# Moving the T4 operand sum from the Vector engine to GpSimd for both halves, with an earlier place for the last down-adapter low split

A Trainium2 kernel in raw Bass, reviewed for correctness before it was run.

## The reference

~~~python
import numpy as np
import jax
import jax.numpy as jnp
def _softmax(x, axis=-1):
    return jax.nn.softmax(x, axis=axis)
def _gelu(x):
    return jax.nn.gelu(x, approximate=True)
def _silu(x):
    return jax.nn.silu(x)
def _sigmoid(x):
    return jax.nn.sigmoid(x)
def _layernorm(x, axis=-1, eps=1e-05):
    m = jnp.mean(x, axis=axis, keepdims=True)
    v = jnp.var(x, axis=axis, keepdims=True)
    return (x - m) / jnp.sqrt(v + eps)
def _scatter_add(tgt, idx, src, axis=0):
    return tgt.at[idx].add(src)
def _segment_sum(src, seg, n):
    return jax.ops.segment_sum(src, seg, n)
kernel_name = 'mk_cond_resid_d4_seqx_r4_663d24'
def setup_inputs(seed: int=0):
    np.random.seed(seed)
    _w = jnp.asarray
    def _rec_inputs():
        import jax
        import jax.numpy as jnp
        _rk = jax.random.key(seed)
        x = -0.000125 + 0.9999 * jax.random.normal(jax.random.fold_in(_rk, 1), (32, 64, 512), jnp.float32)
        _lenS = 64 - jax.random.randint(jax.random.fold_in(_rk, 7), (32,), 0, max(1, 64 // 4) + 1, jnp.int32)
        _lenS2 = 64 - jax.random.randint(jax.random.fold_in(_rk, 8), (32,), 0, max(1, 64 // 4) + 1, jnp.int32)
        itok_B_0_7 = jax.random.randint(jax.random.fold_in(_rk, 11), (32,), 0, 8, jnp.int32)
        fside_8xS_0 = -0.00162727 + 0.0609077 * jax.random.normal(jax.random.fold_in(_rk, 12), (8, 64), jnp.float32)
        itok_B_0_6 = jax.random.randint(jax.random.fold_in(_rk, 13), (32,), 0, 7, jnp.int32)
        itok_B_1_198 = jax.random.randint(jax.random.fold_in(_rk, 14), (32,), 1, 199, jnp.int32)
        return (x, itok_B_0_7, fside_8xS_0, itok_B_0_6, itok_B_1_198)
    x, itok_B_0_7, fside_8xS_0, itok_B_0_6, itok_B_1_198 = _rec_inputs()
    def _L0_cond_setup():
        import jax, jax.numpy as jnp
        import numpy as np
        B, C, T = (64, 64, 512)
        D, N = (64, 8)
        key = jax.random.key(seed)
        k_x, k_s, k_w, k_b = jax.random.split(key, 4)
        scale = 1.0 / np.sqrt(C)
        x = jax.random.normal(k_x, (B, C, T), dtype=jnp.float32)
        subjects = jax.random.randint(k_s, (B,), 0, N, dtype=jnp.int64)
        weights = jax.random.normal(k_w, (N, C, D), dtype=jnp.float32) * scale
        bias = jax.random.normal(k_b, (N, D), dtype=jnp.float32) * scale
        return {'x': x, 'subjects': subjects, 'weights': weights, 'bias': bias}
    _L0_cond_all = _L0_cond_setup()
    _L0_cond_in = {k: v for k, v in _L0_cond_all.items() if k in ('weights',)}
    del _L0_cond_all
    def _L1_cond_setup():
        import jax, jax.numpy as jnp
        import numpy as np
        def _lora_linear(x, W, A, B, adapter_indices):
            base = jnp.einsum('bsd,df->bsf', x, W)
            Ai = A[adapter_indices]
            Bi = B[adapter_indices]
            lora = jnp.einsum('bsr,brf->bsf', jnp.einsum('bsd,bdr->bsr', x, Ai), Bi)
            return base + lora
        key = jax.random.key(seed)
        ks = jax.random.split(key, 10)
        H, I, N, R = (512, 2048, 8, 16)
        B, S = (4, 512)
        std_h = 1.0 / np.sqrt(H)
        std_i = 1.0 / np.sqrt(I)
        x = jax.random.normal(ks[0], (B, S, H), dtype=jnp.float32)
        adapter_indices = jax.random.randint(ks[1], (B,), 0, N, dtype=jnp.int32)
        Wg = jax.random.normal(ks[2], (H, I), dtype=jnp.float32) * std_h
        Wu = jax.random.normal(ks[3], (H, I), dtype=jnp.float32) * std_h
        Wd = jax.random.normal(ks[4], (I, H), dtype=jnp.float32) * std_i
        Ag = jax.random.normal(ks[5], (N, H, R), dtype=jnp.float32) * std_h
        Bg = jnp.zeros((N, R, I), dtype=jnp.float32) + 0.01
        Au = jax.random.normal(ks[6], (N, H, R), dtype=jnp.float32) * std_h
        Bu = jnp.zeros((N, R, I), dtype=jnp.float32) + 0.01
        Ad = jax.random.normal(ks[7], (N, I, R), dtype=jnp.float32) * std_i
        Bd = jnp.zeros((N, R, H), dtype=jnp.float32) + 0.01
        return {'x': x, 'Wg': Wg, 'Wu': Wu, 'Wd': Wd, 'Ag': Ag, 'Bg': Bg, 'Au': Au, 'Bu': Bu, 'Ad': Ad, 'Bd': Bd, 'adapter_indices': adapter_indices}
    _L1_cond_all = _L1_cond_setup()
    _L1_cond_in = {k: v for k, v in _L1_cond_all.items() if k in ('Wg', 'Wu', 'Wd', 'Ag', 'Bg', 'Au', 'Bu', 'Ad', 'Bd')}
    del _L1_cond_all
    def _L2_cond_setup():
        import jax, jax.numpy as jnp
        import numpy as np
        B, T, D_IN, D_OUT = (16, 512, 512, 512)
        N_ADAPTERS, RANK = (8, 16)
        key = jax.random.key(seed)
        k_x, k_w, k_a, k_b, k_s, k_idx = jax.random.split(key, 6)
        x = jax.random.normal(k_x, (B, T, D_IN), dtype=jnp.float32)
        W = jax.random.normal(k_w, (D_OUT, D_IN), dtype=jnp.float32) * (1.0 / np.sqrt(D_IN))
        A = jax.random.normal(k_a, (N_ADAPTERS, RANK, D_IN), dtype=jnp.float32) * 0.02
        Bm = jax.random.normal(k_b, (N_ADAPTERS, D_OUT, RANK), dtype=jnp.float32) * 0.02
        scalings = jnp.ones((N_ADAPTERS,), dtype=jnp.float32)
        adapter_idx = jax.random.randint(k_idx, (B,), 0, N_ADAPTERS, dtype=jnp.int32)
        return {'x': x, 'W': W, 'A': A, 'Bm': Bm, 'scalings': scalings, 'adapter_idx': adapter_idx}
    _L2_cond_all = _L2_cond_setup()
    _L2_cond_in = {k: v for k, v in _L2_cond_all.items() if k in ('W', 'A', 'Bm', 'scalings')}
    del _L2_cond_all
    def _L3_cond_setup():
        import jax, jax.numpy as jnp
        import numpy as np
        B, C, T = (128, 64, 512)
        S, D = (200, 64)
        key = jax.random.key(seed)
        k1, k2, k3 = jax.random.split(key, 3)
        x = jax.random.normal(k1, (B, C, T), dtype=jnp.float32)
        conditions = jax.random.randint(k2, (B,), 0, S, dtype=jnp.int64)
        weights = jax.random.normal(k3, (S, C, D), dtype=jnp.float32) / jnp.sqrt(jnp.float32(C))
        return {'x': x, 'conditions': conditions, 'weights': weights}
    _L3_cond_all = _L3_cond_setup()
    _L3_cond_in = {k: v for k, v in _L3_cond_all.items() if k in ('weights',)}
    del _L3_cond_all
    return {'x': x, 'itok_B_0_7': itok_B_0_7, 'fside_8xS_0': fside_8xS_0, 'itok_B_0_6': itok_B_0_6, 'itok_B_1_198': itok_B_1_198, 'L0_cond_weights': _L0_cond_in['weights'], 'L1_cond_Wg': _L1_cond_in['Wg'], 'L1_cond_Wu': _L1_cond_in['Wu'], 'L1_cond_Wd': _L1_cond_in['Wd'], 'L1_cond_Ag': _L1_cond_in['Ag'], 'L1_cond_Bg': _L1_cond_in['Bg'], 'L1_cond_Au': _L1_cond_in['Au'], 'L1_cond_Bu': _L1_cond_in['Bu'], 'L1_cond_Ad': _L1_cond_in['Ad'], 'L1_cond_Bd': _L1_cond_in['Bd'], 'L2_cond_W': _L2_cond_in['W'], 'L2_cond_A': _L2_cond_in['A'], 'L2_cond_Bm': _L2_cond_in['Bm'], 'L2_cond_scalings': _L2_cond_in['scalings'], 'L3_cond_weights': _L3_cond_in['weights']}
def reference(x, itok_B_0_7, fside_8xS_0, itok_B_0_6, itok_B_1_198, L0_cond_weights, L1_cond_Wg, L1_cond_Wu, L1_cond_Wd, L1_cond_Ag, L1_cond_Bg, L1_cond_Au, L1_cond_Bu, L1_cond_Ad, L1_cond_Bd, L2_cond_W, L2_cond_A, L2_cond_Bm, L2_cond_scalings, L3_cond_weights):
    import jax
    import jax.numpy as jnp
    def _L0_cond_ref(x, subjects, weights, bias):
        import jax, jax.numpy as jnp
        import numpy as np
        B, C, T = (64, 64, 512)
        D, N = (64, 8)
        w = weights[subjects]
        b = bias[subjects]
        out = jnp.einsum('bct,bcd->bdt', x, w)
        out = out + b[:, :, None]
        return out
    def _L1_cond_ref(x, Wg, Wu, Wd, Ag, Bg, Au, Bu, Ad, Bd, adapter_indices):
        import jax, jax.numpy as jnp
        import numpy as np
        def _lora_linear(x, W, A, B, adapter_indices):
            base = jnp.einsum('bsd,df->bsf', x, W)
            Ai = A[adapter_indices]
            Bi = B[adapter_indices]
            lora = jnp.einsum('bsr,brf->bsf', jnp.einsum('bsd,bdr->bsr', x, Ai), Bi)
            return base + lora
        gate = _lora_linear(x, Wg, Ag, Bg, adapter_indices)
        up = _lora_linear(x, Wu, Au, Bu, adapter_indices)
        h = jax.nn.silu(gate) * up
        return _lora_linear(h, Wd, Ad, Bd, adapter_indices)
    def _L2_cond_ref(x, W, A, Bm, scalings, adapter_idx):
        import jax, jax.numpy as jnp
        import numpy as np
        B, T, D_IN, D_OUT = (16, 512, 512, 512)
        N_ADAPTERS, RANK = (8, 16)
        H = jnp.einsum('btd,od->bto', x, W)
        A_b = A[adapter_idx]
        B_b = Bm[adapter_idx]
        s_b = scalings[adapter_idx]
        xa = jnp.einsum('btd,brd->btr', x, A_b)
        delta = jnp.einsum('btr,bor->bto', xa, B_b)
        delta = jax.lax.stop_gradient(delta * s_b[:, None, None])
        return H + delta
    def _L3_cond_ref(x, conditions, weights):
        import jax, jax.numpy as jnp
        import numpy as np
        B, C, T = (128, 64, 512)
        S, D = (200, 64)
        w = weights[conditions]
        return jnp.einsum('bct,bcd->bdt', x, w)
    x = x + _L0_cond_ref(x, itok_B_0_7, L0_cond_weights, fside_8xS_0)
    x = x + _L1_cond_ref(x, L1_cond_Wg, L1_cond_Wu, L1_cond_Wd, L1_cond_Ag, L1_cond_Bg, L1_cond_Au, L1_cond_Bu, L1_cond_Ad, L1_cond_Bd, itok_B_0_7)
    x = x + _L2_cond_ref(x, L2_cond_W, L2_cond_A, L2_cond_Bm, L2_cond_scalings, itok_B_0_6)
    x = x + _L3_cond_ref(x, itok_B_1_198, L3_cond_weights)
    return x
_drawn_inputs = setup_inputs
def setup_inputs(seed=0):
    import zlib
    import numpy as np
    out = dict(_drawn_inputs(seed))
    spreads = {'L1_cond_Bg': (0.009999999776482582, 0.2),
     'L1_cond_Bu': (0.009999999776482582, 0.2),
     'L1_cond_Bd': (0.009999999776482582, 0.2),
     'L2_cond_scalings': (1.0, 0.2)}
    factors = {}
    for name, (base, spread) in spreads.items():
        noise = np.random.default_rng([zlib.crc32(name.encode()), seed]).standard_normal(out[name].shape)
        drawn = base * np.exp(spread * noise) if base else spread * noise
        out[name] = jnp.asarray(drawn.astype(out[name].dtype))
    for name, factor in factors.items():
        out[name] = (out[name] * factor).astype(out[name].dtype)
    return out
~~~

## The kernel before

This version passed the check below.

Parts that the change does not touch are left out, as marked.

~~~python
import concourse.bass as bass
from concourse import mybir
from contextlib import ExitStack
def conditioned_residual_stack(nc, x, idx_a, bias0, idx_b, idx_c, w0, wg, wu, wd, ag, bg, au, bu, ad, bd,
                               w2, a2, b2, scal2, w3, out):
    f32, r32, i32 = mybir.dt.float32, mybir.dt.float32r, mybir.dt.int32
    u32 = mybir.dt.uint32
    ALU = mybir.AluOpType
    ACT = mybir.ActivationFunctionType
    X = mybir.AxisListType.X
    SAMPLES, POS, FEAT = x.shape
    HIDDEN = wg.shape[1]
    ADAPTERS, _, RANK = ag.shape
    P = 128
    PAIRS = SAMPLES // 2
    QUADS = SAMPLES // 4
    HALVES = 2
    HP = PAIRS // HALVES
    HQ = QUADS // HALVES
    QT = 2 * P
    HT = HP * P
    KT = FEAT // P
    FT = HIDDEN // P
    UNITS = FT // 2
    ALL = HALVES * UNITS
    DS = 4
    HALF = DS * RANK
    SLOTS = ADAPTERS * RANK
    DUOS = QUADS
    BROWS = 40
# ... lines 31 to 35 left out
    x1park = nc.dram_tensor("x1park", (P, KT, HT), f32).ap()
    x2park = nc.dram_tensor("x2park", (P, KT, HT), f32).ap()
    btab = [[nc.dram_tensor(f"b{w}tab{i}", (2 * P, 256), f32).ap() for i in range(HIDDEN // 256)] for w in "gu"]
    b2tab = nc.dram_tensor("b2tab", (2 * P, FEAT), f32).ap()
    PR = 2 * RANK
    PROWS = 3 * PR
    B2UNIT = 12
    PASSES = 3
    ctx = ExitStack()
    with ctx:
        def sb(name, shape, dt=f32):
            return ctx.enter_context(nc.sbuf_tensor(name, shape, dt))
        def sem(name):
            return ctx.enter_context(nc.semaphore(name))
        banks = ctx.enter_context(nc.psum_tensor("bank", [P, 8, 512], f32))
# ... lines 51 to 55 left out
        G, U = 0, 1
        XC = sb("XC", [P, 7, 2, 2, 512], r32)
        XA = sb("XA", [P, KT, HT])
        XB = sb("XB", [P, KT, HT])
        WC = sb("WC", [P, 2, 7, 2, 2, P], r32)
        RW = sb("RW", [P, 2, KT, QT])
        SC = sb("SC", [P, 4, QT])
        RD = sb("RD", [P, 2, FEAT])
        wds = sb("wds", [P, 2, 2, FEAT], r32)
        BL = sb("BL", [P, 3, PASSES, QT], r32)
        UT = sb("UT", [P, 2, 2, PASSES, QT], r32)
# ... lines 67 to 109 left out
        XIN = 4
# ... lines 111 to 129 left out
        RS = (0, 3, 2, 1)
# ... lines 131 to 136 left out
        MOVES = ((slice(0, 3, 2), 2, 0), (slice(4, 7, 2), 2, 1), (slice(8, 11), 3, 0), (slice(11, 13), 2, 1))
# ... lines 138 to 150 left out
        XF = [XA, XB]
# ... lines 152 to 155 left out
        XO = [[B11, T2, B21, T3, T1, B22, T4], [B11, B21, T3, T2, B22, T1, T4]]
        def filled(h, slot):
            return 7 * h + XO[h].index(slot) + 1
        xcf = XC[:, :, :, :, :].rearrange("p s a k t -> p (s a k t)")
# ... lines 160 to 162 left out
        BDS = [xcf[:, 8704 + s * 1024:8704 + (s + 1) * 1024].rearrange("p (a t) -> p a t", a=2) for s in range(2)]
# ... lines 164 to 198 left out
        TABS = KT + 1
# ... lines 200 to 208 left out
        LASTP = nP(HALVES - 1, UNITS - 1)
        SHOTS = 6
        SUMMED = 6
# ... lines 212 to 231 left out
        s_xr = [sem(f"s_xr{h}") for h in range(HALVES)]
        s_xt = [sem(f"s_xt{k}") for k in range(4)]
        s_xch, s_xcl = sem("s_xch"), sem("s_xcl")
        s_al, s_araw, s_asum, s_auh, s_aul, s_u, s_sel = (sem(n) for n in
            ("s_al", "s_araw", "s_asum", "s_auh", "s_aul", "s_u", "s_sel"))
# ... lines 237 to 263 left out
        with nc.Block() as block:
            @block.sync
            def _(sp):
# ... lines 267 to 356 left out
                for unit in range(ALL):
# ... lines 358 to 376 left out
                    if unit == UNITS:
                        sp.wait_ge(s_xcl, 14)
                        for k in range(KT):
                            sp.dma_start(b2_raw[:, k, :].rearrange("p (n r) -> p n r", n=ADAPTERS),
# ... lines 381 to 407 left out
                for s in range(2):
                    for q in range(2):
                        sp.wait_ge(c_out[s][q], 16 * (DUOS // 2 + (s == 1 and q == 1)))
            @block.gpsimd
            def _(pool):
                nc.gpsimd.iota(row_i[:, 0:1], [[0, 1]], base=0, channel_multiplier=1).then_inc(s_consts, 1)
                nc.gpsimd.iota(lane, [[0, PAIRS]], base=0, channel_multiplier=1).then_inc(s_consts, 1)
                nc.gpsimd.iota(napt, [[1, PAIRS]], base=0, channel_multiplier=0).then_inc(s_consts, 1)
                nc.gpsimd.memset(ident[:, :], 0.0).then_inc(s_pch, 1)
                pool.wait_ge(s_pch, 1)
                nc.gpsimd.affine_select(out=ident[:, :], in_=ident[:, :], compare_op=ALU.not_equal, fill=1.0, base=0,
                                        pattern=[[-1, P]], channel_multiplier=1).then_inc(s_ident, 1)
                rows3 = w3.rearrange("n c d -> (n c) d")
                def place_w0(p, cols):
# ... lines 422 to 429 left out
                    for half in range(2):
                        rows = slice(half * POS, (half + 1) * POS)
                        last = nc.gpsimd.tensor_tensor(w0bd_of(p)[rows, rows].rearrange("p (c f) -> p c f", f=KT),
                                                       w0tab[rows, bass.ds(cols[half], RANK), :],
                                                       ident[rows, rows].rearrange("p (c f) -> p c f", f=KT), ALU.add)
                    last.then_inc(s_w0c, 1)
                def gather_b(b, half):
# ... lines 437 to 440 left out
                    if b == 0:
                        if half == 0:
                            pool.wait_ge(s_poffs, 1)
                        else:
                            pool.wait_ge(s_u, 1)
                    elif half == 0:
                        if b >= 2:
                            pool.wait_ge(s_prod, 8 * (b - 2) + 8)
                        if b == 2 * UNITS + 1:
                            pool.wait_ge(s_u, 3)
                    else:
                        pool.wait_ge(s_prod, 8 * (b - 1) + 7)
                    place = b_place(b, half)
                    for x in range(PASSES):
                        at = 2 * HALVES * x + 2 * h + half
                        nc.gpsimd.indirect_dma_start(
                            BL[:, place, x, :].bitcast(f32), None, btab[b % 2][i],
                            bass.IndirectOffsetOnAxis(poffs[:, at:at + 1].bitcast(u32), 0)).then_inc(s_bin[place], 16)
                def adapters(n, count):
                    values = nc.values_load_multi_w_load_instructions(idx[0:1, 0, n:n + count], [mybir.EngineType.Pool],
                                                                      min_val=0, max_val=ADAPTERS - 1)[1]
                    return [v * RANK for v in values]
                def select_a(h, q, cols):
                    if q == 0:
                        pool.wait_ge(s_al, 32 * (h + 1))
                        pool.wait_ge(s_w0c, PAIRS if h else HP + 4)
                    if q == 2 and h == 0:
                        pool.wait_ge(s_w0c, PAIRS - 2)
                    if h:
                        if q == 0:
                            pool.wait_ge(s_add, 6 * nP(0, UNITS - 1) + 5)
                        else:
                            pool.wait_ge(s_hid, 4 * (UNITS - 1) + 1 + q)
                    for s in range(DS):
                        last = nc.gpsimd.tensor_copy(
                            araw[q].rearrange("p k (j m) -> p j k m", j=2)[:, :, :, s * RANK:(s + 1) * RANK],
                            tabA[:, :, bass.ds(cols[DS * q + s], RANK), :].rearrange("p j (k c) f -> p j k (c f)", k=KT))
                    last.then_inc(s_araw, 1)
                def move_matrices():
                    pool.wait_ge(s_prod, 8 * nP(0, UNITS - 1) + 8)
                    nc.gpsimd.memset(moves[:, :, 1:8:2, :].bitcast(f32), 0.0)
                    for at, n, e in MOVES:
                        last = nc.gpsimd.tensor_copy(moves[:, :, at, :],
                                                     ident4[:, :, e, :].unsqueeze(2).to_broadcast([P, 2, n, PR]))
                    last.then_inc(s_moves, 1)
                def select_ad(unit, cols):
# ... lines 487 to 492 left out
                    for n, col in enumerate(cols):
                        last = nc.gpsimd.tensor_copy(adsel[:, :, n // DS, n % DS * RANK:(n % DS + 1) * RANK],
                                                     ad_raw[:, 2 * i:2 * i + 2, bass.ds(col, RANK)])
                    last.then_inc(s_adsel, 1)
                pool.wait_ge(s_idx[0], 16)
                cols = []
                for n, count in ((0, 4), (4, 6), (10, 6)):
                    cols += adapters(n, count)
                    for p in range(n // 2, (n + count) // 2):
                        place_w0(p, cols[2 * p:2 * p + 2])
                late = adapters(16, 8)
                for p in range(HP, HP + 4):
                    place_w0(p, late[2 * (p - HP):2 * (p - HP) + 2])
                select_a(0, 0, cols)
                select_a(0, 1, cols)
                late += adapters(24, 8)
                for p in range(HP + 4, PAIRS):
                    if p == PAIRS - 2:
                        select_a(0, 2, cols)
                        select_a(0, 3, cols)
                    place_w0(p, late[2 * (p - HP):2 * (p - HP) + 2])
                pool.wait_ge(s_w0c, PAIRS)
                gather_b(0, 0)
                for unit in range(ALL):
                    h, i = unit // UNITS, unit % UNITS
                    b = 2 * unit
                    gather_b(b, 1)
                    gather_b(b + 1, 0)
                    if unit:
                        select_ad(unit, cols)
                    gather_b(b + 1, 1)
                    if unit + 1 == ALL:
                        continue
                    gather_b(b + 2, 0)
                    if unit == 0:
                        select_ad(unit, cols)
                    if i == UNITS - 1:
                        cols = adapters(2 * HP, 8) + adapters(2 * HP + 8, 8)
                        for q in range(HQ):
                            select_a(1, q, cols)
                        move_matrices()
                    if h and 1 <= i <= 4:
                        if i == 1:
                            pool.wait_ge(s_offs, 1)
                            pool.wait_ge(s_xcl, 14)
                        for p in range(4 * (i - 1), 4 * i):
                            nc.gpsimd.indirect_dma_start(
                                w3raw[:, p, :], None, rows3,
                                bass.IndirectOffsetOnAxis(offs[:, 1, p:p + 1].bitcast(u32), 0)).then_inc(s_w3, 16)
                def bd_gather(d):
                    if d >= 2:
                        pool.wait_ge(s_bdl, d - 1)
                    else:
                        pool.wait_ge(s_xcl, 14)
                        pool.wait_ge(s_boffs, 1)
                    nc.gpsimd.indirect_dma_start(
                        bd_raw[d % 2], None, bd_rows,
                        bass.IndirectOffsetOnAxis(boffs[:, d:d + 1].bitcast(u32), 0)).then_inc(s_bdld[d % 2], 16)
                def bd_low(d):
                    pool.wait_ge(s_bdh, d + 1)
                    nc.gpsimd.tensor_tensor(BDS[d % 2][:, 1, :], bd_raw[d % 2], BDS[d % 2][:, 0, :].bitcast(f32),
                                            ALU.subtract).then_inc(s_bdl, 1)
                def ranks_b(n):
                    values = nc.values_load_multi_w_load_instructions(idx[0:1, 1, n:n + 8], [mybir.EngineType.Pool],
                                                                      min_val=0, max_val=ADAPTERS - 1)[1]
                    return [v * RANK for v in values]
                def a2_columns(p, cols):
# ... lines 560 to 564 left out
                    for half in range(2):
                        last = nc.gpsimd.tensor_copy(
                            W2A[:, :, :, at + half * RANK:at + (half + 1) * RANK],
                            A2T[:, :, :, bass.ds(cols[half], RANK)])
                    last.then_inc(c_a2, 1)
                def b2_gather(p):
                    if p >= 2:
                        pool.wait_ge(c_l2, p - 1)
                    else:
                        pool.wait_ge(s_prod, 8 * LASTP + 8)
                    nc.gpsimd.indirect_dma_start(
                        B2P[p % 2].bitcast(f32), None, b2tab,
                        bass.IndirectOffsetOnAxis(offs[0:PROWS, 0, p:p + 1].bitcast(u32), 0)).then_inc(s_b2in[p % 2], 16)
# ... lines 578 to 599 left out
            def _(act):
# ... lines 601 to 612 left out
                def xc_high(h, slot):
                    at = {B11: 1, T2: 2, T1: 3, B21: 4, T3: 5, T4: 7, B22: 8}[slot]
                    if slot in (B11, B21):
                        act.wait_ge(*x1_there(HP * h + HP // 2))
                    elif slot == B22:
                        act.wait_ge(s_xr[0], SUMMED)
                        act.wait_ge(*x1_there(HP * h + HP))
                    else:
                        act.wait_ge(s_xt[{T3: 0, T2: 1, T4: 2, T1: 3}[slot]], h + 1)
                    if h:
                        act.wait_ge(s_prod, 8 * nP(h - 1, UNITS - 1) + at)
                    nc.scalar.activation(XC[:, slot, 0, :, :], xc_raw[h][slot], ACT.Copy).then_inc(s_xch, 1)
                def raw_high(t, w, n_before, ready):
                    act.wait_ge(ready, 16 * (w + 1))
# ... lines 627 to 720 left out
                def up_window(unit):
# ... lines 722 to 733 left out
                    if turn:
                        xc_high(1, B21)
                    hs_high(unit, 1, 0, 3)
                    if i == UNITS - 1:
# ... lines 738 to 740 left out
                    if turn:
                        xc_high(1, T3)
                        xc_high(1, T2)
                act.wait_ge(s_ones, 1)
                nc.scalar.activation(early[:, :], ones[:, 0:1].bitcast(f32), ACT.Silu)
# ... lines 746 to 758 left out
                xr_copy(SUMMED + 1)
                xc_high(0, T2)
                xr_copy(HP)
                xr_copy(HP + 1)
# ... lines 763 to 894 left out
            def _(dve):
# ... lines 896 to 980 left out
                def bias_table():
# ... lines 982 to 984 left out
                    link(nc.vector.tensor_copy(bias_high, biasraw[32:BROWS, :]))
                    link(nc.vector.tensor_tensor(biasraw[32:BROWS, :], biasraw[32:BROWS, :], bias_high.bitcast(f32), ALU.subtract))
                def biases(h):
                    at = slice(h * 2 * HP, (h + 1) * 2 * HP)
# ... lines 989 to 1019 left out
                    at = p * P
                    nc.vector.tensor_tensor(XA[:, :, at:at + P], l0_bank(p)[:, :].rearrange("p (k t) -> p k t", k=KT),
                                            bias_all[:, at:at + P].unsqueeze(1).to_broadcast([P, KT, P]), ALU.add).then_inc(s_xr[0], 1)
                def xc_low(h, slot):
                    dve.wait_ge(s_xch, filled(h, slot))
                    nc.vector.tensor_tensor(XC[:, slot, 1, :, :], xc_raw[h][slot], XC[:, slot, 0, :, :].bitcast(f32),
                                            ALU.subtract).then_inc(s_xcl, 1)
                def t3_sum(h):
                    dve.wait_ge(s_xr[0], SUMMED)
                    dve.wait_ge(*x1_there(HP * (h + 1)))
                    if h:
                        dve.wait_ge(s_x1st, 16 * HP)
                    _, _, b12, b22 = blocks(XF[h])
                    nc.vector.tensor_tensor(xc_raw[h][T3], b12, b22, ALU.subtract).then_inc(s_xt[0], 1)
                def t2_sum(h):
                    dve.wait_ge(s_xt[0], h + 1)
                    dve.wait_ge(s_xcl, filled(h, B11))
                    nc.vector.tensor_tensor(xc_raw[h][T2], xc_raw[h][B11], xc_raw[h][T3], ALU.subtract).then_inc(s_xt[1], 1)
                def t4_sum(h):
                    dve.wait_ge(s_xt[1], h + 1)
                    dve.wait_ge(s_xcl, filled(h, B21))
                    if h == 0:
                        dve.wait_ge(s_xcl, filled(h, T2))
                    nc.vector.tensor_tensor(xc_raw[h][T4], xc_raw[h][B21], xc_raw[h][T2], ALU.subtract).then_inc(s_xt[2], 1)
                def t1_sum(h):
                    dve.wait_ge(s_xt[1], h + 1)
                    dve.wait_ge(s_xcl, filled(h, T3))
                    nc.vector.tensor_tensor(xc_raw[h][T1], xc_raw[h][B22], xc_raw[h][T2], ALU.subtract).then_inc(s_xt[3], 1)
                def a_sum(h):
                    dve.wait_ge(s_araw, HQ * h + HQ)
                    nc.vector.tensor_tensor(tmp[:, 1:3, QT:512], tmp[:, 1:3, QT:512], tmp[:, 1:3, 0:QT], ALU.add).then_inc(s_asum, 1)
                def combine(t, w, ready):
                    dve.wait_ge(ready[0], ready[1])
                    a11, a12 = RW[:, t, 0:2, 0:P], RW[:, t, 2:4, 0:P]
                    a21, a22 = RW[:, t, 0:2, P:QT], RW[:, t, 2:4, P:QT]
                    s1, s2, s3, s4 = (SC[:, k, :].rearrange("p (k f) -> p k f", k=2) for k in range(4))
                    if t == U:
                        dve.wait_ge(s_wl[G], w + 1)
                    elif w:
                        dve.wait_ge(s_wl[U], w)
                    nc.vector.tensor_tensor(s1, a21, a22, ALU.add).then_inc(s_comb[t], 1)
                    nc.vector.tensor_tensor(s3, a21, a11, ALU.subtract)
                    dve.wait_ge(s_comb[t], 3 * w + 1)
                    nc.vector.tensor_tensor(s2, s1, a11, ALU.subtract).then_inc(s_comb[t], 1)
                    dve.wait_ge(s_comb[t], 3 * w + 2)
                    nc.vector.tensor_tensor(s4, a12, s2, ALU.subtract).then_inc(s_comb[t], 1)
                def raw_low(t, w):
                    raw = RW[:, t, :, :]
                    dve.wait_ge(s_wh[t], 2 * w + 1)
                    nc.vector.tensor_tensor(WC[:, t, A11:A12 + 1, 1, :, :],
                                            raw[:, :, 0:P].rearrange("p (s k) f -> p s k f", s=2),
                                            WC[:, t, A11:A12 + 1, 0, :, :].bitcast(f32), ALU.subtract)
                    nc.vector.tensor_tensor(WC[:, t, A22, 1, :, :], raw[:, 2:4, P:QT],
                                            WC[:, t, A22, 0, :, :].bitcast(f32), ALU.subtract).then_inc(s_wr[t], 1)
                def sums_low(t, w):
                    dve.wait_ge(s_wh[t], 2 * w + 2)
                    nc.vector.tensor_tensor(WC[:, t, S1:S4 + 1, 1, :, :],
                                            SC[:, :, :].rearrange("p s (k f) -> p s k f", k=2),
                                            WC[:, t, S1:S4 + 1, 0, :, :].bitcast(f32), ALU.subtract).then_inc(s_wl[t], 1)
                def w_low(t, w):
                    raw_low(t, w)
# ... lines 1081 to 1085 left out
                def a_low(h, q):
                    dve.wait_ge(s_auh, HQ * h + q + 1)
                    nc.vector.tensor_tensor(a_split(q // 2, 1, q % 2), araw[q], a_split(q // 2, 0, q % 2).bitcast(f32),
                                            ALU.subtract).then_inc(s_aul, 1)
                def b_low(unit):
                    dve.wait_ge(s_bh, unit + 1)
                    nc.vector.tensor_tensor(b_split[min(unit, 1)][:, 1, :, :], b_raw[min(unit, 1)],
                                            b_split[min(unit, 1)][:, 0, :, :].bitcast(f32), ALU.subtract).then_inc(s_bl, 1)
                def wd_low(unit):
                    for f in range(2):
                        dve.wait_ge(s_wdh, 2 * unit + f + 1)
                        nc.vector.tensor_tensor(wds[:, f, 1, :], RD[:, f, :], wds[:, f, 0, :].bitcast(f32),
                                                ALU.subtract).then_inc(s_wdl, 1)
                def ad_low(unit):
                    dve.wait_ge(s_adh, unit + 1)
                    nc.vector.tensor_tensor(ads[:, :, :, 1, :], adsel[:, :, :, :], ads[:, :, :, 0, :].bitcast(f32),
                                            ALU.subtract).then_inc(s_adl, 1)
                def sum_u2(n):
                    dve.wait_ge(s_p1, n + 1)
# ... lines 1105 to 1131 left out
                def hs_low(unit, f, t, order):
                    dve.wait_ge(s_hh, 4 * unit + order)
                    at = slice(t * 512, (t + 1) * 512)
                    nc.vector.tensor_tensor(hs[:, f, 1, at], hid[:, 2 * f + t, :], hs[:, f, 0, at].bitcast(f32),
                                            ALU.subtract).then_inc(s_hl, 1)
                def evict(unit, j):
                    g = HP * unit + j
# ... lines 1139 to 1145 left out
                def u_low(h, t):
                    dve.wait_ge(s_uh, 2 * h + t + 1)
                    nc.vector.tensor_tensor(us[t][:, 1, :], u_bank(h, t)[:, :], us[t][:, 0, :].bitcast(f32),
                                            ALU.subtract).then_inc(s_ul, 1)
                def u_own(h, m):
                    t, kind = m // 3, m % 3
# ... lines 1152 to 1169 left out
                def gate_window(unit):
# ... lines 1171 to 1194 left out
                    if i:
                        ad_low(unit - 1)
                    if unit not in (0, 1, UNITS):
                        sum_u3(n)
# ... lines 1199 to 1207 left out
                def up_window(unit):
# ... lines 1209 to 1215 left out
                    if unit == B2UNIT:
                        dve.wait_ge(s_b2h, 1)
                        nc.vector.tensor_tensor(b2_split[:, 1, :], psE[:, :], b2_split[:, 0, :].bitcast(f32),
                                                ALU.subtract).then_inc(s_b2l, 1)
                    if unit + 1 < ALL and not turn:
                        w_low(G, unit + 1)
# ... lines 1222 to 1226 left out
                    sum_half22(n, tmp[:, 3, :], 1)
                    if len(slots[2]) < 2:
                        hs_low(unit, 0, 0, 1)
                    evicts(unit, slots[2], 0)
                    if len(slots[2]) == 2:
                        hs_low(unit, 0, 0, 1)
                    evicts(unit, slots[2], 1)
                    sum_c22(n, tmp[:, 3, :])
                    gated(unit, n, 3, 2, 2)
                    if turn:
                        xc_low(1, B21)
                    sum_c21(n, tmp[:, 2, :])
                    gated(unit, n, 2, 3, 3)
                    evicts(unit, slots[3], 0)
                    hs_low(unit, 1, 0, 2)
                    evicts(unit, slots[3], 1)
                    if i == UNITS - 1:
                        wd_low(unit)
                    hs_low(unit, 1, 1, 3)
                    if unit == 2:
                        t3_sum(1)
                        offsets(1, 2)
                    if unit == 3:
                        scalings()
                    if unit == 5:
                        rows_of_b2()
                    if unit == ALL - 2:
                        w3_identity(0)
                        w3_identity(1)
                    if unit == ALL - 1:
                        w2_identity()
                def evicts(unit, quads, which):
                    tiles = [2 * at + t for at in quads for t in range(2)]
                    for j in (tiles[-1:] if which else tiles[:-1]):
                        evict(unit - 1, j)
                rows_of_ranks()
                dve.wait_ge(s_idx[0], 16)
# ... lines 1264 to 1276 left out
                raw_low(G, 0)
                xr_sum(5)
                xc_low(0, B11)
                t3_sum(0)
                t2_sum(0)
                sums_low(G, 0)
                xc_low(0, T2)
                xc_low(0, B21)
                a_low(0, 0)
                a_low(0, 1)
                xc_low(0, T3)
                t1_sum(0)
                b_low(0)
                a_sum(0)
                xc_low(0, T1)
                xc_low(0, B22)
                a_low(0, 2)
                a_low(0, 3)
                t4_sum(0)
                u_low(0, 0)
                sum_u2(0)
                u_low(0, 1)
                xc_low(0, T4)
                p_combine(0)
                u_own(0, 0)
                u_own(0, 1)
                u_own(0, 2)
                u_own(0, 3)
                b_low(1)
                for unit in range(ALL):
                    gate_window(unit)
                    up_window(unit)
                    if unit == UNITS - 1:
                        n = 2 * unit + 1
                        ad_low(unit)
                        sum_c12(n, tmp[:, 1, :])
                        evict(unit, 0)
                        gated(unit, n, 1, 4, 4)
                        evict(unit, 1)
                        hs_low(unit, 0, 1, 4)
                        a_low(1, 0)
                        a_low(1, 1)
                        evict(unit, 2)
                        evict(unit, 3)
                        xc_low(1, T3)
                        a_sum(1)
                        t1_sum(1)
                        xc_low(1, T2)
                        xc_low(1, B22)
                        a_low(1, 2)
                        a_low(1, 3)
                        evict(unit, 4)
                        xc_low(1, T1)
                        evict(unit, 5)
                        u_low(1, 0)
                        g_combine(unit + 1)
                        raw_low(G, unit + 1)
                        t4_sum(1)
                        sums_low(G, unit + 1)
                        evict(unit, 6)
                        u_low(1, 1)
                        evict(unit, 7)
                        for m in range(SHOTS):
                            u_own(1, m)
                        xc_low(1, T4)
                        ud_mask(0)
                def table_low(n):
                    dve.wait_ge(s_th, n + 1)
                    to, _, cols = tab[n]
                    nc.vector.tensor_tensor(to[1], cols(tab_bank[n % 2][:, :]), to[0].bitcast(f32),
                                            ALU.subtract).then_inc(s_tl, 1)
                def ud_low(h):
                    dve.wait_ge(s_udh, h + 1)
                    nc.vector.tensor_tensor(uds[h][:, 1, :], udq[h], uds[h][:, 0, :].bitcast(f32),
                                            ALU.subtract).then_inc(s_udl, 1)
                def x2_sum(half):
                    d, q = half // 2, half % 2
# ... lines 1354 to 1361 left out
                def xt_low(d):
                    dve.wait_ge(c_xh, d + 1)
                    nc.vector.tensor_tensor(x2t[d % 2][:, 1, :, :], x2_of(d), x2t[d % 2][:, 0, :, :].bitcast(f32),
                                            ALU.subtract).then_inc(c_xl, 1)
                def u2_mask(p):
                    dve.wait_ge(c_l2a, p + 1)
# ... lines 1368 to 1373 left out
                                            banks[:, first, a:a + 2 * RANK].rearrange("p (b r) -> p b r", r=RANK),
                                            mask2[:, p, :].unsqueeze(2).to_broadcast([P, 2, RANK]), ALU.mult).then_inc(c_um, 1)
                def u2_low(p):
                    dve.wait_ge(c_uh, p + 1)
                    nc.vector.tensor_tensor(u2p[p % 2][:, 1, :], u2, u2p[p % 2][:, 0, :].bitcast(f32), ALU.subtract).then_inc(c_ul, 1)
                def x3_low(p):
                    dve.wait_ge(c_x3h, p + 1)
                    nc.vector.tensor_tensor(halves(x3s[p % 2][:, 1, :]), x3_of(p), halves(x3s[p % 2][:, 0, :]).bitcast(f32),
                                            ALU.subtract).then_inc(c_x3l, 1)
                def w3_low(p):
                    q = p % 2
                    dve.wait_ge(c_w3h, p + 1)
                    for half in range(2):
                        rows = slice(half * POS, (half + 1) * POS)
                        last = nc.vector.tensor_tensor(w3bd[q][rows, 1, rows], w3raw[rows, p, :],
                                                       w3bd[q][rows, 0, rows].bitcast(f32), ALU.subtract)
                    last.then_inc(c_w3l, 1)
                n, unit = LASTP, ALL - 1
                ad_low(unit)
                sum_c12(n, tmp[:, 1, :])
                evict(unit, 0)
                gated(unit, n, 1, 4, 4)
                evict(unit, 1)
                ud_low(0)
                hs_low(unit, 0, 1, 4)
                table_low(0)
                evict(unit, 2)
                table_low(1)
                evict(unit, 3)
                x2_sum(0)
                table_low(2)
                evict(unit, 4)
                table_low(3)
                evict(unit, 5)
                x2_sum(1)
                nc.vector.tensor_copy(ident_r, ident[:, :]).then_inc(s_idr, 1)
                table_low(4)
# ... lines 1411 to 1435 left out
                for c in range(2):
                    dve.wait_ge(c_x3h, PAIRS + c)
                    high, low = (halves(x3s[p % 2][:, a, :])[:, c, :] for a in range(2))
                    nc.vector.tensor_tensor(low, x3_of(p)[:, c, :], high.bitcast(f32), ALU.subtract).then_inc(c_x3l, 1)
            @block.tensor
            def _(pe):
                THREE = ((0, 0), (0, 1), (1, 0))
# ... lines 1443 to 1465 left out
                def adapters_in(h, t):
                    pe.wait_ge(s_aul, HQ * h + 2 * t + 2)
                    slots = ((B11, B21), (T3, B22))[t]
                    for slot in slots:
                        pe.wait_ge(s_xcl, filled(h, slot))
                    if h:
                        pe.wait_ge(s_um, SHOTS * h)
# ... lines 1473 to 1518 left out
                def p6_product(n, t):
                    if n:
                        pe.wait_ge(s_add, 6 * (n - 1) + 5)
                    product(psB, t, S2, T2, True).then_inc(s_prod, 1)
                def p5_product(n, t):
                    if n:
                        pe.wait_ge(s_add, 6 * (n - 1) + 6)
                    product(psC, t, S1, T1, True).then_inc(s_prod, 1)
                def first_gate_products():
                    pe.wait_ge(s_xcl, filled(0, B11))
                    pe.wait_ge(s_wr[G], 1)
                    p1_product(0, G)
                    layer0(HP)
                    layer0(HP + 1)
                    pe.wait_ge(s_wl[G], 1)
                    pe.wait_ge(s_xcl, filled(0, T2))
                    p6_product(0, G)
                    layer0(HP + 2)
# ... lines 1537 to 1539 left out
                    layer0(HP + 5)
                    pe.wait_ge(s_xcl, filled(0, T1))
                    p5_product(0, G)
                    adapters_in(0, 1)
# ... lines 1544 to 1547 left out
                def second_half_products(unit):
                    h, n = unit // UNITS, 2 * unit
                    pe.wait_ge(s_xcl, filled(h, B11))
                    pe.wait_ge(s_wr[G], unit + 1)
                    select(h, 0)
# ... lines 1553 to 1555 left out
                    pe.wait_ge(s_wl[G], unit + 1)
                    pe.wait_ge(s_xcl, filled(h, T2))
                    p6_product(n, G)
                    select(h, 3)
                    select(h, 4)
                    select(h, 5)
                    pe.wait_ge(s_xcl, filled(h, T1))
                    pe.wait_ge(s_um, SHOTS * h + 6)
                    p5_product(n, G)
                def c11_product(n, t, b):
                    pe.wait_ge(s_p1, n + 1)
                    product(psA, t, A12, B21, False)
                    if n == 0:
                        select(0, 2)
# ... lines 1570 to 1578 left out
                def c21_product(n, t, b, order):
# ... lines 1580 to 1587 left out
                    pe.wait_ge(s_add, 6 * n + 2)
                    product(psB, t, A22, T4, False)
                    lora(psB, 1, t, 0, b, False).then_inc(s_prod, 1)
                def c12_product(n, t, b):
# ... lines 1592 to 1641 left out
                def gate_and_up(unit):
# ... lines 1643 to 1656 left out
                    if i == 0:
                        pe.wait_ge(s_xcl, filled(unit // UNITS, T4))
                    c21_product(n, G, 2 * unit, 4 * unit + 1)
                    for at in slots[1]:
                        downs(unit - 1, at)
                    if i == 0:
                        pe.wait_ge(s_xcl, filled(unit // UNITS, B22))
                    c12_product(n, G, 2 * unit)
                    n += 1
# ... lines 1666 to 1812 left out
_INS = ['x', 'itok_B_0_7', 'fside_8xS_0', 'itok_B_0_6', 'itok_B_1_198', 'L0_cond_weights', 'L1_cond_Wg', 'L1_cond_Wu',
        'L1_cond_Wd', 'L1_cond_Ag', 'L1_cond_Bg', 'L1_cond_Au', 'L1_cond_Bu', 'L1_cond_Ad', 'L1_cond_Bd', 'L2_cond_W',
        'L2_cond_A', 'L2_cond_Bm', 'L2_cond_scalings', 'L3_cond_weights']
_OUTS = [((32, 64, 512), 'float32')]
def kernel(**inputs):
# ... lines 1818 to 1823 left out
    for name in _INS:
        a = _np.ascontiguousarray(inputs[name])
        arrays[f"in_{name}_dram"] = a
        args.append(nc.dram_tensor(f"in_{name}_dram", a.shape, _mybir.dt.from_np(a.dtype), kind="ExternalInput").ap())
    for i, (shape, dtype) in enumerate(_OUTS):
        dt = _mybir.dt.from_np(_np.dtype(dtype))
        args.append(nc.dram_tensor(f"out_{i}_dram", shape, dt, kind="ExternalOutput").ap())
# ... lines 1831 to 1834 left out
~~~

## The change

The Vector engine is the busy engine at start-up and at the turn between the two halves. The change therefore gives the Strassen-Winograd sum T4 = B21 - T2 to GpSimd, placed after its weight selection for half 0 and after its move matrices for half 1. An extra wait on the T1 sum protects half 0, where T1 reads the same T2. The last unit's `ad_low` moves into `up_window`, beside `wd_low`, so that the product tail starts with `sum_c12`.

~~~diff
--- before.py
+++ after.py
@@ -455,8 +455,15 @@
                         at = 2 * HALVES * x + 2 * h + half
                         nc.gpsimd.indirect_dma_start(
                             BL[:, place, x, :].bitcast(f32), None, btab[b % 2][i],
                             bass.IndirectOffsetOnAxis(poffs[:, at:at + 1].bitcast(u32), 0)).then_inc(s_bin[place], 16)
+                def t4_sum(h):
+                    pool.wait_ge(s_xt[1], h + 1)
+                    pool.wait_ge(s_xcl, filled(h, B21))
+                    if h == 0:
+                        pool.wait_ge(s_xcl, filled(h, T2))
+                        pool.wait_ge(s_xt[3], 1)
+                    nc.gpsimd.tensor_tensor(xc_raw[h][T4], xc_raw[h][B21], xc_raw[h][T2], ALU.subtract).then_inc(s_xt[2], 1)
                 def adapters(n, count):
                     values = nc.values_load_multi_w_load_instructions(idx[0:1, 0, n:n + count], [mybir.EngineType.Pool],
                                                                       min_val=0, max_val=ADAPTERS - 1)[1]
                     return [v * RANK for v in values]
@@ -511,8 +518,9 @@
                         select_a(0, 2, cols)
                         select_a(0, 3, cols)
                     place_w0(p, late[2 * (p - HP):2 * (p - HP) + 2])
                 pool.wait_ge(s_w0c, PAIRS)
+                t4_sum(0)
                 gather_b(0, 0)
                 for unit in range(ALL):
                     h, i = unit // UNITS, unit % UNITS
                     b = 2 * unit
@@ -530,8 +538,9 @@
                         cols = adapters(2 * HP, 8) + adapters(2 * HP + 8, 8)
                         for q in range(HQ):
                             select_a(1, q, cols)
                         move_matrices()
+                        t4_sum(1)
                     if h and 1 <= i <= 4:
                         if i == 1:
                             pool.wait_ge(s_offs, 1)
                             pool.wait_ge(s_xcl, 14)
@@ -1034,14 +1043,8 @@
                 def t2_sum(h):
                     dve.wait_ge(s_xt[0], h + 1)
                     dve.wait_ge(s_xcl, filled(h, B11))
                     nc.vector.tensor_tensor(xc_raw[h][T2], xc_raw[h][B11], xc_raw[h][T3], ALU.subtract).then_inc(s_xt[1], 1)
-                def t4_sum(h):
-                    dve.wait_ge(s_xt[1], h + 1)
-                    dve.wait_ge(s_xcl, filled(h, B21))
-                    if h == 0:
-                        dve.wait_ge(s_xcl, filled(h, T2))
-                    nc.vector.tensor_tensor(xc_raw[h][T4], xc_raw[h][B21], xc_raw[h][T2], ALU.subtract).then_inc(s_xt[2], 1)
                 def t1_sum(h):
                     dve.wait_ge(s_xt[1], h + 1)
                     dve.wait_ge(s_xcl, filled(h, T3))
                     nc.vector.tensor_tensor(xc_raw[h][T1], xc_raw[h][B22], xc_raw[h][T2], ALU.subtract).then_inc(s_xt[3], 1)
@@ -1241,8 +1244,9 @@
                     hs_low(unit, 1, 0, 2)
                     evicts(unit, slots[3], 1)
                     if i == UNITS - 1:
                         wd_low(unit)
+                        ad_low(unit)
                     hs_low(unit, 1, 1, 3)
                     if unit == 2:
                         t3_sum(1)
                         offsets(1, 2)
@@ -1291,9 +1295,8 @@
                 xc_low(0, T1)
                 xc_low(0, B22)
                 a_low(0, 2)
                 a_low(0, 3)
-                t4_sum(0)
                 u_low(0, 0)
                 sum_u2(0)
                 u_low(0, 1)
                 xc_low(0, T4)
@@ -1307,9 +1310,8 @@
                     gate_window(unit)
                     up_window(unit)
                     if unit == UNITS - 1:
                         n = 2 * unit + 1
-                        ad_low(unit)
                         sum_c12(n, tmp[:, 1, :])
                         evict(unit, 0)
                         gated(unit, n, 1, 4, 4)
                         evict(unit, 1)
@@ -1330,9 +1332,8 @@
                         evict(unit, 5)
                         u_low(1, 0)
                         g_combine(unit + 1)
                         raw_low(G, unit + 1)
-                        t4_sum(1)
                         sums_low(G, unit + 1)
                         evict(unit, 6)
                         u_low(1, 1)
                         evict(unit, 7)
@@ -1388,9 +1389,8 @@
                         last = nc.vector.tensor_tensor(w3bd[q][rows, 1, rows], w3raw[rows, p, :],
                                                        w3bd[q][rows, 0, rows].bitcast(f32), ALU.subtract)
                     last.then_inc(c_w3l, 1)
                 n, unit = LASTP, ALL - 1
-                ad_low(unit)
                 sum_c12(n, tmp[:, 1, :])
                 evict(unit, 0)
                 gated(unit, n, 1, 4, 4)
                 evict(unit, 1)
~~~

## The check

The check is the build for the chip, then a run in the instruction-level simulator with its race detector on. The run must end, and the outputs must be finite and agree with the reference within bounds. The ways it can end:

A. it passes
B. a data race: two accesses to the same memory (SBUF, PSUM or DRAM) that nothing orders, a PSUM bank conflict among them
C. a semaphore race: a wait that different increments can meet, or an increment or clear that is not ordered with a wait and can change what the wait sees
D. deadlock or hang: instructions wait on each other for ever, whether the build finds the cycle, the simulator stops, or the run times out
E. NaN or inf turns up in an output or on the way
F. wrong values: finite, but they differ from the reference by more than the check allows
G. a read of memory that was never written or still holds another tile's data, or an access out of bounds
H. the build refuses the kernel: no space, an operand or instruction that the hardware rules do not allow, or a check of the builder such as low-precision accumulation
I. the chip stops the program with an error

## The review, before the run

**T4 destination, half 0.** The layout of `xc_raw` is not shown, so it is inferred from the waits. Half 0's x1 must survive in `XA`, and T4 waits for `filled(0, T2)`, so T4 very likely overwrites T2's scratch.
- T2 is read by `xc_high(0, T2)`, `xc_low(0, T2)` and `t1_sum(0)`.
- The first two are closed by `s_xcl`. `filled(0, B21)` is 3 and `filled(0, T2)` is 2, and each `xc_low` first waits on `s_xch`.
- In the old order `xc_low(0, T1)`, which waits for `s_xch` at 5, stood on Vector between `t1_sum(0)` and `t4_sum(0)`, and `xc_high(0, T1)` waits for `s_xt[3]`. The third used to be closed by Vector order. It is now closed by `pool.wait_ge(s_xt[3], 1)`, which only `t1_sum` increments.

**T4 destination, half 1.** `t2_sum` waits for B11 and `t4_sum` waits for B21, which fits in-place writes over those blocks of `XB`.
- `filled(1, B21)` is 9, after both reads of B21.
- T1 reads B22 and T2 and writes T3's place, so no T1 wait is needed.
- The park store of `XB` is ordered by `s_x1st`, then `t3_sum(1)`, then `t2_sum(1)`, then `s_xt[1] >= 2`.

**Readers of T4.** `xc_high(h, T4)` waits for `s_xt[2] >= h + 1`, and `xc_low(h, T4)` waits for `s_xch` at 7 or 14. The chain is GpSimd, ScalarE, Vector. Vector passes `xc_low(0, T4)` before any `evict` writes `XA`, so GpSimd's read of B21 is ordered before it. The visible reuses wait for `s_xcl` 14.

**Removed Vector waits.** They could have fenced later Vector work. `t1_sum` runs earlier and waits for more: `s_xcl` 4 against 3 in half 0, 10 against 9 in half 1, and the same `s_xt[1]`. Nothing visible is lost.

**Semaphore counts.** `s_xt[2]` still gets two increments, now from one other engine. `s_xcl` order matches `XO`. `s_adl` still gets one increment per unit, in unit order.

**Deadlock, half 0.** GpSimd now blocks before `gather_b(0, 0)` until T1 is summed. Before `t1_sum(0)`, Vector needs `a_low(0, 0)` and `a_low(0, 1)`. Their `select_a` calls are earlier in GpSimd's order. `b_low(0)` comes after T1. The gathered B rows feed the lora products, after the start-up products. The unseen part is any wait in `place_w0(14)` and `place_w0(15)`. It would close a cycle only if it needed work that waits for T4, such as a ScalarE copy issued after `xc_high(0, T4)`. Tensor issues `layer0` up to pair 13 before its T1 wait, so that looks unlikely.

**Deadlock, half 1.** With UNITS = 8, `move_matrices` waits for `s_prod` 128, assuming the last half-0 product set is n = 15. That is the end of half 0 and needs no half-1 T4. `select_a(1, 3)` waits for `s_hid` 32, the fourth `gated` of unit 7, which precedes T4's use on every visible path. `xc_high(1, B22)` needs the same 128 and precedes T4 in the fill order.

**`ad_low` move (units 7 and 15).** It now runs ahead of `hs_low(unit, 1, 1, 3)` and, in unit 15, `w2_identity()`. A hang needs `ad_high` to depend on one of those. `select_ad(7)` follows `gather_b(15, 0)`, which waits for `s_prod` 112, so it is early. ScalarE has a hidden `i == UNITS - 1` block in the matching place. The overwrite of `ads` is guarded through `s_adh`, since ScalarE must itself wait for Tensor before writing the high part.

**Engine rules.** The Trainium skill's PSUM page says GpSimd cannot reach PSUM. B21 is in `XA` or `XB`, both SBUF. T2's half-0 scratch is presumably SBUF too. The Trainium skill's GPSIMD page warns that consecutive GpSimd instructions do not synchronise its cores. T4's inputs come from other engines behind semaphores, so this does not apply. Shapes are unchanged, and the fp32 subtraction is the same.

**Least trusted place.** Half 0's `t4_sum` on GpSimd deserves the least trust: its scratch and the waits of `place_w0` are out of sight. Next is any ScalarE write that used `s_xt[2]` as evidence of Vector progress.

A 0.77, B 0.08, C 0.01, D 0.07, E 0.005, F 0.02, G 0.01, H 0.03, I 0.005

Forecast: A

## The result

The version passed the check.

## An earlier try

An earlier version of this change failed with a data race:

~~~text
RaceCondition: Single-core race (core 0)
READ(hid) without proper synchronization with prior op WRITE(hid) which is Pool instruction #59, but this READ is only synchronized with Pool instructions through #42.
Prior Instruction I-1074 :  PL TensorTensor wait:S[s_xcl]>=2 out=[dt.float32@hid_set+1024:[[2048, 128], [1, 1024]]] in=[dt.float32@XA_set+2048:[[4096, 128], [1024, 2], [1, 512]], dt.float32@hid_set+1024:[[2048, 128], [1, 1024]]] op=AluOpType.subtract  update:S[s_xt2]++1
Current Instruction I-5725 : DVE TensorTensor wait:S[s_xcl]>=4 out=[dt.float32@hid_set:[[2048, 128], [1, 1024]]] in=[dt.float32@XA_set+2560:[[4096, 128], [1024, 2], [1, 512]], dt.float32@hid_set+1024:[[2048, 128], [1, 1024]]] op=AluOpType.subtract  update:S[s_xt3]++1
~~~

From that version to this one:

~~~diff
--- before.py
+++ after.py
@@ -455,18 +455,19 @@
                         at = 2 * HALVES * x + 2 * h + half
                         nc.gpsimd.indirect_dma_start(
                             BL[:, place, x, :].bitcast(f32), None, btab[b % 2][i],
                             bass.IndirectOffsetOnAxis(poffs[:, at:at + 1].bitcast(u32), 0)).then_inc(s_bin[place], 16)
                 def t4_sum(h):
                     pool.wait_ge(s_xt[1], h + 1)
                     pool.wait_ge(s_xcl, filled(h, B21))
                     if h == 0:
                         pool.wait_ge(s_xcl, filled(h, T2))
+                        pool.wait_ge(s_xt[3], 1)
                     nc.gpsimd.tensor_tensor(xc_raw[h][T4], xc_raw[h][B21], xc_raw[h][T2], ALU.subtract).then_inc(s_xt[2], 1)
                 def adapters(n, count):
                     values = nc.values_load_multi_w_load_instructions(idx[0:1, 0, n:n + count], [mybir.EngineType.Pool],
                                                                       min_val=0, max_val=ADAPTERS - 1)[1]
                     return [v * RANK for v in values]
                 def select_a(h, q, cols):
                     if q == 0:
                         pool.wait_ge(s_al, 32 * (h + 1))
                         pool.wait_ge(s_w0c, PAIRS if h else HP + 4)
~~~

## Which parts matter

Each of these was run through the same check:

- the change without its part at lines 515 to 534 (from `gather_b(0, 0)`) of the kernel before: deadlocked ("DeadlockException: Deadlock detected! / simulate(): machine quiescent with 31 timeline(s) still parked — deadlock: /   core 0 I-1103: parked on SemWait { wait: SyncWait { sync_type: semaphore, id: 174, ant_name: Some("s_prod"), wait_mode: sem_ge_imm, wait_value: Some(7), wait_reg: None }, receive_overhead_ns: 8 }")
- the change without its part at lines 1038 to 1043 (from `def t4_sum(h):`) of the kernel before: passed the check

## Why

**Half 0: T4 overwrites T2.** The earlier try's trace gives the layout. The GpSimd instruction reads `XA_set+2048` and `hid_set+1024` and writes `hid_set+1024`, so T4 lands on T2's scratch. The Vector instruction that increments `s_xt3` also reads `hid_set+1024`; it is `t1_sum(0)`, and T2 is its second operand.

Two of T2's readers, `xc_high(0, T2)` and `xc_low(0, T2)`, are closed by `s_xcl`. `XO[0]` puts T2 second and B21 third, and each `xc_low` waits for its `xc_high` through `s_xch`. T1 is the third reader. While both sums were on Vector, Vector's own waits closed it: between `t1_sum(0)` and `t4_sum(0)` came `xc_low(0, T1)`, which waits for `s_xch` at 5, and `xc_high(0, T1)` waits for `s_xt[3]`.

The line that closes it now is `pool.wait_ge(s_xt[3], 1)`. In the code shown only `t1_sum` increments that semaphore, and its first increment is half 0's.

**The slip that breaks it.** The earlier try lacked only that line and failed with the data race. Its remaining waits were `s_xt[1] >= 1` and `s_xcl` at 3 and 2. In Vector order, `xc_low(0, B21)` brings `s_xcl` to 3, and then come `a_low(0, 0)`, `a_low(0, 1)`, `xc_low(0, T3)` and `t1_sum(0)`. GpSimd could therefore write before T1 read, and T1 would become B22 - (B21 - T2).

**Half 1 needs no T1 wait.** The line stands under `if h == 0`, and the version passed with the race detector on. The detector thus saw no unordered write of T4 over T2 there. The waits suggest that it writes over B21, whose split is complete at `s_xcl` 9, but the definition of `xc_raw` is left out.

**Later reuse of the scratch.** `xc_high(h, T4)` waits for `s_xt[2] >= h + 1`, and `xc_low(h, T4)` waits for `s_xch` at 7 or 14. In half 0 Vector passes that point before its windows, where the `gated` calls, whose body is left out, appear to refill `hid`. Those refills therefore stay ordered behind GpSimd's sum, although Vector no longer makes it.

**The two new calls must exist.** The run without the part from `gather_b(0, 0)` keeps the definition on GpSimd, but nothing calls it, so nothing increments `s_xt[2]`.
- In code order ScalarE gets no further than `xc_high(0, T4)`, and Vector no further than `xc_low(0, T4)`, on `s_xch` 7.
- Tensor gets no further than the wait before `c21_product`, `pe.wait_ge(s_xcl, filled(unit // UNITS, T4))`, which is 7.
- In unit 0 GpSimd comes to `gather_b(0, 1)` and `gather_b(1, 0)`, then to `gather_b(1, 1)`, which waits for `s_prod` at 8 * 0 + 7 = 7.

The `at` table in `xc_high` makes T4's product the seventh. The parked wait on `s_prod` with value 7 fits this chain. The message does not name an engine, and a hidden line could hold an equal wait.

**The leftover definition.** The run that kept Vector's `t4_sum` definition passed, because nothing calls it any more.

**GpSimd's new block.** `t4_sum(0)` holds back `gather_b(0, 0)` until T1 is done. The `select_a(0, 0)` and `select_a(0, 1)` calls behind Vector's `a_low(0, 0)` and `a_low(0, 1)` come earlier in GpSimd's order. `b_low(0)` comes after `t1_sum(0)` on Vector. No cycle closes, as the pass confirms.

**The `ad_low` move.** `gate_window` gives units 0 to 6 and 8 to 14; `up_window` now gives 7 and 15. Each unit still has one increment of `s_adl`, in order.

**Not settled.** No run has the `ad_low` move alone or left out. Dropping the `s_xcl` waits in `t4_sum` was not run. In half 0 they look redundant, because T1 itself waits for `s_xcl` 4.

## On a chip

The pass does not show whether the move saves time: the Trainium skill's "SBUF — State Buffer" page says that a Vector instruction with two SBUF inputs contends with a GpSimd instruction that reads SBUF, and the second to issue blocks. T4 on GpSimd reads two SBUF operands beside such Vector work, so any gain would have to be measured on a chip. No run on a chip is shown.

## The review in hindsight

The review was right, and for the right reason. The deciding step was to list all the readers of T2's scratch and ask which of them had lost an order, though the old order came from Vector's wait in `xc_low(0, T1)` and not from program order alone: "The third used to be closed by Vector order. It is now closed by `pool.wait_ge(s_xt[3], 1)`". The earlier try shows that this one line separates a race from a pass.

The layout of `xc_raw` is left out of the listing. The review inferred from the extra wait on `filled(0, T2)` that T4 overwrites T2, and said that this was an inference. The trace confirms it at `hid_set+1024`. It also stated, for half 1, that T1 writes T3's place; the trace shows only that T1 in half 0 writes `hid_set` at offset 0, and does not show T3.

It also checked what the removed Vector waits might have fenced, and compared values: `s_xcl` 4 against 3, and 10 against 9. Its chain from `s_xt[2]` through ScalarE to Vector is the first part of the one that explains the deadlock when the calls are left out.

It named as its least trusted points the hidden scratch, the hidden waits in `place_w0`, and any ScalarE write that took `s_xt[2]` as evidence of Vector progress, which the page could not settle.

## What to carry to other kernels

When an instruction moves to another engine, list every earlier reader of the bytes it writes, and find which of them only the waits that the old engine had passed protected. Each of those needs an order through a wait, direct or through a chain, or an explicit drain: here one missing wait on the T1 sum was a data race. Ask the same about the writers of the bytes it reads, and about later accesses to the bytes it reads or writes. A wait that shows one reader has finished need not cover another reader of the same scratch. Check also that the moved helper is called on its new engine, since a definition without calls left a semaphore that nobody raises, and the run deadlocked.
